# A change to a kernel

A Trainium2 kernel in Tile for eight cores. Each change is traced through the code before it is run; then its result is given, and at the end why.

## The inputs

From the reference program:

~~~python
kernel_name = 'mk_adaln_ffn_d1_seqx_r2_a36507'
~~~

The reference program's inputs, by name, type and shape, before any split over the cores:

~~~text
x: bfloat16 [4, 1024, 1024]
fside_BxSxS_0: bfloat16 [4, 1024, 1024]
cond_512: bfloat16 [4, 256]
L0_cond_w: bfloat16 [1024]
L0_cond_u: bfloat16 [1024]
L0_ffn_weight: bfloat16 [1024, 1024]
L0_ffn_bias: bfloat16 [1024]
~~~

## The kernel

This version passes the check below.

~~~python
from contextlib import ExitStack
from concourse import mybir, bass
from concourse.libnrt import PhysicalAddress, logical_to_physical_core_id, get_dma_mask_from_physical
from concourse.masks import make_identity
AF = mybir.ActivationFunctionType
OP = mybir.AluOpType
AX = mybir.AxisListType
ET = mybir.EngineType
BF = mybir.dt.bfloat16
F32 = mybir.dt.float32
CORES = ("core_a", "core_b", "hbm")
NB = 4
ORDER = """
c1 kca0 kcb0 eka0 cpe cw ekva0 c2 ce cs ekb0 c3 wred cu ekvb0 sl2
wsg id0a0 sd0a0 id0b0 c7 sd0b0 kc1 kc2 id10 sl0 c4 wd euk0 c6 in00 sd10
wpe0 c5 wpe1 sn00 wcp1 in10 aek2 ent sn10 wcp0 ek1 cde0 eukvo0 wbc euk1 ek2
ekm1 ekv1 cdo0 lne0 xb10 id01 eukve0 lno0 eukvo1 id11 sd01 rqe0 xb00 rqo0 sd11 cne0
eukve1 cno0 tabS nme0 nmo0 in01 sig3 ekv2 in11 a2a0 id02 sig0 sn01 cde1 sig1 id12
cdo1 g00 in02 kc3 sig2 g10 f0a0 tabE sn11 f0b0 lne1 sd02 lno1 in12 o00 rqe1
cne1 snd00 rqo1 sd12 cno1 nme1 xb12 aek3 f1a0 nmo1 a2a1 sn02 euk2 f1b0 xb01 o10
ek3 cde2 g01 snd10 id03 cdo2 lne2 g11 eukve2 rqe2 id13 f0a1 sn12 lno2 rqo2 xb11
f0b1 sd03 f1a1 sl3 eukvo2 o01 cne2 sd13 euk3 snd01 cno2 nme2 ekv3 nmo2 f1b1 o11
a2a2 cde3 xb13 cdo3 snd11 lne3 eukve3 in03 lno3 g02 xb02 in13 g12 rqe3 rqo3 xb03
f0a2 sn03 f0b2 eukvo3 sn13 o02 f1a2 snd02 cne3 cno3 nme3 nmo3 f1b2 a2a3 o12 snd12
g03 g13 wm f0xa3 f0xb3 f0ya3 o0x3 f0yb3 snd0x3 f1xa3 o0y3 f1xb3 snd0y3 f1ya3 o1x3 f1yb3
snd1x3 o1y3 snd1y3
""".split()
ENGINE = """
wred:S sl2:S wsg:V sl0:S c4:G wcp1:V wcp0:V eukvo0:G ekv1:V xb10:G eukve0:V eukvo1:V
xb00:G eukve1:G ekv2:G id02:V id12:G g00:V g10:G xb12:G xb01:G g01:V id03:V g11:V
eukve2:V id13:G xb11:G sl3:S eukvo2:G ekv3:G xb13:V eukve3:V g02:V xb02:G g12:V xb03:G
eukvo3:G g03:V g13:V
"""
EUK = 'dass'
INJ_DVE = '23'
K4 = True
XPE = ''
LATE = '123'
WARM = 12
PD = ''
Q2 = ''
E30 = 10686474581524.463
def input_shard_spec():
    return {
        "x": (None, CORES, None),
        "fside_BxSxS_0": (None, None, CORES),
        "L0_cond_w": (CORES,),
        "L0_cond_u": (CORES,),
        "L0_ffn_weight": (CORES, None),
    }
def kernel(tc, ins, outs):
    nc = tc.nc
    V, S, G, T, SP = nc.vector, nc.scalar, nc.gpsimd, nc.tensor, nc.sync
    x, kv, cond = ins["x"], ins["fside_BxSxS_0"], ins["cond_512"]
    w, u = ins["L0_cond_w"], ins["L0_cond_u"]
    wt, bias = ins["L0_ffn_weight"], ins["L0_ffn_bias"]
    out = outs[0]
    groups = [list(range(8))]
    with (
        tc.sbuf_pool(name="const", bufs=1) as cp,
        tc.sbuf_pool(name="work", bufs=2) as wp,
        tc.psum_pool(name="ptr", bufs=2) as ptr,
        tc.psum_pool(name="pu", bufs=2) as pu,
        tc.psum_pool(name="pf", bufs=2) as pf,
        tc.psum_pool(name="po", bufs=2) as po,
    ):
        wall = cp.tile([128, 8, 1024], BF, name="wall")
        arecv = [cp.tile([128, 8, 128], BF, name=f"arecv{b}") for b in range(NB)]
        quarters = {"2": Q2, "3": "01"}
        names = [
            [f"{h}{q}" for h in "01" for q in ("xy" if h in quarters.get(str(b), "") else " ")] for b in range(NB)
        ]
        names = [[nm.strip() for nm in ns] for ns in names]
        pieces = [
            [(512 * int(nm[0]) + 256 * (nm[1:] == "y"), 256 if nm[1:] else 512) for nm in ns] for ns in names
        ]
        orecv = [
            [cp.tile([128, 7, n], BF, name=f"orecv{b}_{lo}") for lo, n in pieces[b]] for b in range(NB)
        ]
        vts = [cp.tile([128, 2, n], BF, name=f"vt{i}") for i, n in enumerate((512, 512, 1024))]
        vt = [vts[0][:, :, :], vts[1][:, :, :], vts[2][:, :, 0:512], vts[2][:, :, 512:1024]]
        xt = [cp.tile([128, 8, 128], BF, name=f"xt{b}") for b in range(NB)]
        xrow = [cp.tile([128, 1024], BF, name=f"xrow{b}") for b in range(NB)]
        wsb = cp.tile([128, 1024], BF, name="wsb")
        condr = cp.tile([NB, 256], BF, name="condr")
        wu = cp.tile([128, 2], BF, name="wu")
        biasb = cp.tile([128, 1024], BF, name="biasb")
        def load_xrow(b):
            SP.dma_start(out=xrow[b][:], in_=x[b])
        with tc.manual_schedule(engines={ET.SP, ET.Activation}):
            for i, (lo, n) in enumerate(((0, 1), (1, 1), (2, 2))):
                SP.dma_start_transpose(out=vts[i][:], in_=kv[lo : lo + n].rearrange("b (m e) c -> (b m) (e c)", e=2))
            for b in range(NB):
                if str(b) not in XPE:
                    SP.dma_start_transpose(out=xt[b][:], in_=x[b])
            S.dma_start(out=condr[:], in_=cond[:, :])
            S.preload_act_table_set("natural_log_exp_and_others")
            S.dma_start(out=wu[:, 0:1], in_=w[:].rearrange("(c o) -> c o", o=1))
            S.dma_start(out=wu[:, 1:2], in_=u[:].rearrange("(c o) -> c o", o=1))
            S.dma_start(out=wsb[:], in_=wt[:, :])
            for b in map(int, XPE):
                load_xrow(b)
            SP.dma_start(out=biasb[:], in_=bias[:].rearrange("(o f) -> o f", o=1).broadcast_to([128, 1024]))
            for b in range(NB):
                if str(b) not in XPE + LATE:
                    load_xrow(b)
        pid = SP.partition_id()
        ident = cp.tile([128, 128], BF, name="ident")
        make_identity(nc, ident[:])
        def small(name, n=NB, p=128):
            return cp.tile([p, n], F32, name=name)
        ones, sums, sdiag = small("ones", 128, NB), small("sums", 1, NB), small("sdiag", NB, NB)
        tf, dec, dec2, fac, lnfac, cap, lnf, lna = (small(n) for n in ("tf", "dec", "dec2", "fac", "lnfac", "cap", "lnf", "lna"))
        half1, slackb, uf, eu, kcap, ew, e1, tiny, thirty, lnhalf, asum, al2 = (
            small(n, 1) for n in ("half1", "slackb", "uf", "eu", "kcap", "ew", "e1", "tiny", "thirty", "lnhalf", "asum", "al2")
        )
        diag = [cp.tile([128, 128], BF, name=f"diag{b}") for b in range(NB)]
        power = [ident, diag[0]] + [cp.tile([128, 128], BF, name=f"power{i}") for i in (2, 3) if K4]
        dec4 = small("dec4")
        sgn = cp.tile([128, 1024], BF, name="sgn")
        wdiag = cp.tile([128, 128], BF, name="wdiag")
        wmine = cp.tile([128, 1024], BF, name="wmine")
        dummy = cp.tile([128, 256], BF, name="dummy")
        xb = [[cp.tile([128, 512], F32, name=f"xb{b}{h}") for h in range(2)] for b in range(NB)]
        aek = {}
        for b in map(int, INJ_DVE):
            aek[b] = [cp.tile([128, 513], BF, name=f"aek{b}{e}") for e in range(2)]
            G.memset(aek[b][0][:, 512:513], 0.0)
            G.memset(aek[b][1][:, 0:1], 0.0)
        engine = {n: {"S": S, "V": V, "G": G}[e] for n, e in (p.split(":") for p in ENGINE.split())}
        st = [dict(v=vt[b]) for b in range(NB)]
        g = {}
        ops = {}
        with (
            tc.manual_schedule(engines={ET.Activation, ET.PE, ET.DVE, ET.Pool, ET.SP}),
            ExitStack() as stack,
        ):
            def ent():
                cc = g["cc"] = stack.enter_context(
                    tc.collective(
                        replica_groups=groups,
                        shared_outs=[wall[:]] + [t[:] for t in arecv] + [t[:] for ts in orecv for t in ts],
                        sems=1 + NB + sum(len(p) for p in pieces) + 3,
                    )
                )
                g["sw"], g["sa"], g["so"], g["loc"] = cc.sems[0], cc.sems[1 : 1 + NB], cc.sems[1 + NB : -3], cc.sems[-3:]
            sent = []
            def warm(n, pool=po, **kw):
                ps = pool.tile([128, 512], F32, **kw) if kw else pool.tile([128, 512], F32, name="pout")
                for _ in range(n):
                    T.matmul(ps[:, 0:256], dummy[:, 0:128], dummy[:], start=True, stop=True)
            def c1():
                V.tensor_reduce(sums[:], condr[:], AX.X, OP.add)
                V.tensor_scalar(sdiag[:], ident[0:NB, 0:NB], sums[:, 0:1], None, OP.mult)
            def cpe():
                g["pc"] = pu.tile([128, NB], F32, name="pc", tag="u")
                T.matmul(g["pc"][:], ones[:], sdiag[:], start=True, stop=True)
            def cw():
                S.activation(ew[:], wu[:, 0:1], AF.Exp)
                S.activation(e1[:], ew[:], AF.Exp, scale=-1.0, bias=lnhalf[:, 0:1])
            def c2():
                V.tensor_scalar(tf[:], g["pc"][:], -1.0, 80.0, OP.mult, OP.min)
            def ce():
                S.activation(tf[:], tf[:], AF.Exp)
            def c3():
                V.tensor_scalar(tf[:], tf[:], 1.0, None, OP.add)
                V.reciprocal(tf[:], tf[:])
                V.tensor_scalar(dec[:], tf[:], 1.0, e1[:, 0:1], OP.add, OP.mult)
                V.tensor_scalar(diag[0][:], ident[:], dec[:, 0:1], None, OP.mult)
                V.tensor_tensor(dec2[:], dec[:], dec[:], OP.mult)
                if K4:
                    V.tensor_scalar(power[2][:], ident[:], dec2[:, 0:1], None, OP.mult)
                    V.tensor_scalar(power[3][:], ident[:], dec2[:, 0:1], dec[:, 0:1], OP.mult, OP.mult)
                    V.tensor_tensor(dec4[:], dec2[:], dec2[:], OP.mult)
            def cs():
                V.tensor_copy(uf[:], wu[:, 1:2])
                V.tensor_scalar(slackb[:], uf[:], -1.0, 30.0, OP.mult, OP.add)
                V.tensor_scalar(kcap[:], slackb[:], 30.0, 88.0, OP.max, OP.min)
            def cu():
                S.activation(eu[:], uf[:], AF.Exp)
            def c4():
                eng = engine["c4"]
                eng.tensor_scalar(fac[:], tf[:], 0.2, 0.8, OP.mult, OP.add)
                eng.tensor_scalar(cap[:], fac[:], 1e8, None, OP.mult)
                for b in range(1, NB):
                    eng.tensor_scalar(diag[b][:], ident[:], dec[:, b : b + 1], None, OP.mult)
            def c7():
                S.activation(lnf[:], tf[:], AF.Ln, scale=0.5, bias=half1[:, 0:1])
            def c6():
                V.tensor_scalar(lna[:], lnf[:], ew[:, 0:1], None, OP.subtract)
            def c5():
                S.activation(lnfac[:], fac[:], AF.Ln)
            def wred():
                if engine["wred"] is S:
                    S.activation(wmine[:], wsb[:], AF.Abs, accum_out=asum[:, 0:1])
                else:
                    V.tensor_reduce(asum[:], wsb[:], AX.X, OP.add, apply_absolute_value=True)
            def wsg():
                engine["wsg"].tensor_scalar(sgn[:], wsb[:], 0.0, 0.5, OP.is_ge, OP.subtract)
            def wd():
                V.tensor_scalar(al2[:], asum[:], 2.0 / 1024.0, None, OP.mult)
                V.tensor_scalar(wdiag[:], ident[:], al2[:, 0:1], None, OP.mult)
            def wpe(h):
                g[h] = po.tile([128, 512], F32, name="pout")
                for i in range(4):
                    cb = h * 4 + i
                    T.matmul(g[h][:, i * 128 : (i + 1) * 128], sgn[:, cb * 128 : (cb + 1) * 128], wdiag[:], start=True, stop=True)
            def wcp(h):
                cols = slice(h * 512, (h + 1) * 512)
                if engine[f"wcp{h}"] is S:
                    S.activation(wmine[:, cols], g[h][:], AF.Copy)
                else:
                    V.tensor_copy(wmine[:, cols], g[h][:])
            def wbc():
                cc = g["cc"]
                inc = cc.remote_dma_broadcast_einops(wall[:], wmine[:], remote_sem=g["sw"], repeat="R p f -> S p R f")
                cc.wait_inc(g["sw"], inc, acquire=[wall[:]])
            def sig_t(b):
                pt = st[b]["sigt"] = ptr.tile([128, 8, 128], BF, name="pt")
                for j in range(8):
                    T.transpose(pt[:, j, :], xrow[b][:, j * 128 : (j + 1) * 128], ident[:])
            def sigmoid(b):
                S.activation(xt[b][:], st[b]["sigt"][:] if str(b) in XPE else xt[b][:], AF.Sigmoid)
            def kc0(h):
                kc = st[0][f"kc{h}"] = cp.tile([128, 2, 256], BF, name=f"kc0{h}")
                V.tensor_scalar(kc[:], vt[0][:, :, 256 * h : 256 * h + 256], 30.0, None, OP.min)
            def ek0(h):
                ek = st[0][f"ek{h}"] = cp.tile([128, 2, 256], BF, name=f"ek0{h}")
                S.activation(ek[:], st[0][f"kc{h}"][:], AF.Exp)
            def ekv0(h):
                if h == 0:
                    st[0]["ekv"] = wp.tile([128, 2, 512], BF, name="ekv")
                cols = slice(256 * h, 256 * h + 256)
                V.tensor_tensor(st[0]["ekv"][:, :, cols], st[0][f"ek{h}"][:], st[0]["v"][:, :, cols], OP.mult)
            def id00(h):
                ea, eb = st[0]["ek0"], st[0].get("ek1")
                up = st[0][f"ud0{h}"] = pu.tile([128, 512], F32, name="up", tag="u")
                cur = ea if h == 0 else eb
                T.matmul(up[:, 0:256], ident[:], cur[:, 0, :], start=True, stop=False)
                if h == 1:
                    T.matmul(up[:, 0:1], diag[0][:], ea[:, 1, 255:256], start=False, stop=False)
                T.matmul(up[:, 1:256], diag[0][:], cur[:, 1, 0:255], start=False, stop=True)
            def sd00(h):
                a2 = dec2[:, 0:1].broadcast_to([128, 256])
                if h == 0:
                    st[0]["rd0"] = wp.tile([128, 512], BF, name="rd0")
                res = st[0]["rd0"]
                cols = slice(256 * h, 256 * h + 256)
                V.tensor_tensor_scan(
                    res[:, cols], a2, st[0][f"ud0{h}"][:, 0:256], 0.0 if h == 0 else res[:, 255:256], OP.mult, OP.add
                )
            def id10():
                ea, eb = st[0]["ek0"], st[0]["ek1"]
                up = st[0]["ud1"] = pu.tile([128, 512], F32, name="up", tag="u")
                T.matmul(up[:, 0:256], ident[:], ea[:, 1, :], start=True, stop=False)
                T.matmul(up[:, 256:512], ident[:], eb[:, 1, :], start=False, stop=False)
                T.matmul(up[:, 0:255], diag[0][:], ea[:, 0, 1:256], start=False, stop=False)
                T.matmul(up[:, 255:511], diag[0][:], eb[:, 0, :], start=False, stop=True)
            def by4(t):
                return [t[:, r % 2, r // 2 :: 2] for r in range(4)]
            def mac(out_ap, i, src, start=False, stop=False):
                T.matmul(out_ap, power[i][:], src, start=start, stop=stop)
            def k4_id00(h):
                xs = by4(st[0][f"ek{h}"])
                up = st[0][f"ud0{h}"] = pu.tile([128, 512], F32, name="up", tag="u")
                mac(up[:, 0:128], 0, xs[0], start=True)
                if h == 1:
                    before = by4(st[0]["ek0"])
                    for i in (1, 2, 3):
                        mac(up[:, 0:1], i, before[4 - i][:, 127:128])
                for i in (1, 2, 3):
                    mac(up[:, 1:128], i, xs[4 - i][:, 0:127], stop=i == 3)
            def k4_sd00(h):
                if h == 0:
                    st[0]["rd0"] = wp.tile([128, 512], BF, name="rd0")
                res = st[0]["rd0"]
                V.tensor_tensor_scan(
                    res[:, 128 * h : 128 * h + 128],
                    dec4[:, 0:1].broadcast_to([128, 128]),
                    st[0][f"ud0{h}"][:, 0:128],
                    0.0 if h == 0 else res[:, 127:128],
                    OP.mult,
                    OP.add,
                )
            def k4_id10():
                xa, xc = by4(st[0]["ek0"]), by4(st[0]["ek1"])
                up = st[0]["ud1"] = pu.tile([128, 512], F32, name="up", tag="u")
                mac(up[:, 0:128], 0, xa[3], start=True)
                mac(up[:, 128:256], 0, xc[3])
                for i in (1, 2, 3):
                    mac(up[:, 0:127], i, xa[i - 1][:, 1:128])
                    mac(up[:, 127:255], i, xc[i - 1], stop=i == 3)
            def k4_inject(back):
                xs = by4(st[0]["ekv"])
                up = st[0][f"un{back}"] = pu.tile([128, 512], F32, name="up", tag="u")
                mac(up[:, 0:256], 0, xs[3 if back else 0], start=True)
                for i in (1, 2, 3):
                    if back:
                        mac(up[:, 0:255], i, xs[i - 1][:, 1:256], stop=i == 3)
                    else:
                        mac(up[:, 1:256], i, xs[4 - i][:, 0:255], stop=i == 3)
            def k4_scan(nm, back):
                res = st[0][f"r{nm}{back}"] = wp.tile([128, 512], BF, name=f"r{nm}{back}")
                step = -1 if back else 1
                V.tensor_tensor_scan(
                    res[:, 0:256][:, ::step],
                    dec4[:, 0:1].broadcast_to([128, 256]),
                    st[0][f"u{nm}{back}"][:, 0:256][:, ::step],
                    0.0,
                    OP.mult,
                    OP.add,
                )
            def k4_combine(nm, e):
                ctr = st[0]["euk"][:, e, :] if nm == "d" else st[0][f"eukv{e}"][:]
                ps = st[0][f"c{nm}{e}"] = pf.tile([128, 512], F32, name="ps", tag="f")
                mac(ps[:], 0, ctr, start=True)
                for r in (e, e + 2):
                    o = ps[:, r // 2 :: 2]
                    for i in (1, 2):
                        if nm == "n":
                            mac(o, abs(r - i), by4(st[0]["ekv"])[i])
                        else:
                            mac(o[:, 0:128], abs(r - i), by4(st[0]["ek0"])[i])
                            mac(o[:, 128:256], abs(r - i), by4(st[0]["ek1"])[i])
                    mac(o, r, st[0][f"r{nm}0"][:, 0:256])
                    mac(o, 3 - r, st[0][f"r{nm}1"][:, 0:256], stop=r == e + 2)
            def front_kc(b):
                st[b]["kc"] = wp.tile([128, 2, 512], BF, name="kc")
                V.tensor_scalar(st[b]["kc"][:], st[b]["v"][:], kcap[:, 0:1] if EUK[b] == "a" else 30.0, None, OP.min)
            def front_ek(b):
                st[b]["ek"] = st[b]["E"] = wp.tile([128, 2, 512], BF, name="E")
                S.activation(st[b]["ek"][:], st[b]["kc"][:], AF.Exp)
            def front_ekm(b):
                st[b]["ek"] = wp.tile([128, 2, 512], BF, name="ekm", bufs=1)
                V.tensor_scalar(st[b]["ek"][:], st[b]["E"][:], E30, None, OP.min)
            def front_aek(b):
                S.activation(aek[b][0][:, 0:512], st[b]["kc"][:, 0, :], AF.Exp, bias=lna[:, b : b + 1])
                S.activation(aek[b][1][:, 1:513], st[b]["kc"][:, 1, :], AF.Exp, bias=lna[:, b : b + 1])
            def front_ekv(b):
                st[b]["ekv"] = wp.tile([128, 2, 512], BF, name="ekv")
                engine[f"ekv{b}"].tensor_tensor(st[b]["ekv"][:], st[b]["ek"][:], st[b]["v"][:], OP.mult)
            def front_sl(b):
                st[b]["sl"] = wp.tile([128, 2, 512], F32, name="slack", bufs=2)
                if engine[f"sl{b}"] is V:
                    V.tensor_scalar(st[b]["sl"][:], st[b]["v"][:], uf[:, 0:1], 30.0, OP.add, OP.min)
                else:
                    S.activation(st[b]["sl"][:], st[b]["v"][:], AF.Relu, scale=-1.0, bias=slackb[:, 0:1])
            def front_euk(b):
                st[b]["euk"] = wp.tile([128, 2, 512], BF, name="euk")
                if EUK[b] == "a":
                    V.tensor_scalar(st[b]["euk"][:], st[b]["E"][:], eu[:, 0:1], E30, OP.mult, OP.min)
                elif engine[f"sl{b}"] is V:
                    S.activation(st[b]["euk"][:], st[b]["sl"][:], AF.Exp)
                else:
                    S.activation(st[b]["euk"][:], st[b]["sl"][:], AF.Exp, scale=-1.0, bias=thirty[:, 0:1])
            def front_eukv(b, e):
                st[b][f"eukv{e}"] = wp.tile([128, 512], BF, name=f"eukv{e}")
                engine[f"eukv{'eo'[e]}{b}"].tensor_tensor(st[b][f"eukv{e}"][:], st[b]["euk"][:, e, :], st[b]["v"][:, e, :], OP.mult)
            SRC = {"d": "ek", "n": "ekv"}
            def inject(b, nm, back):
                if b == 0 and (nm == "d" or K4):
                    return (k4_id10() if K4 else id10()) if nm == "d" else k4_inject(back)
                d, src = diag[b][:], st[b][SRC[nm]]
                if nm == "d" and b in aek:
                    up = st[b][f"u{nm}{back}"] = wp.tile([128, 512], BF, name=f"ub{back}")
                    eng = engine[f"id{back}{b}"]
                    if back:
                        eng.tensor_tensor(up[:], src[:, 1, :], aek[b][0][:, 1:513], OP.add)
                    else:
                        eng.tensor_tensor(up[:], src[:, 0, :], aek[b][1][:, 0:512], OP.add)
                    return
                up = pu.tile([128, 512], F32, name="up", tag="u")
                if not back:
                    T.matmul(up[:], ident[:], src[:, 0, :], start=True, stop=False)
                    T.matmul(up[:, 1:512], d, src[:, 1, 0:511], start=False, stop=True)
                else:
                    T.matmul(up[:], ident[:], src[:, 1, :], start=True, stop=False)
                    T.matmul(up[:, 0:511], d, src[:, 0, 1:512], start=False, stop=True)
                st[b][f"u{nm}{back}"] = up
            def scan(b, nm, back):
                if b == 0 and K4:
                    return k4_scan(nm, back)
                a2 = dec2[:, b : b + 1].broadcast_to([128, 512])
                up = st[b][f"u{nm}{back}"]
                res = wp.tile([128, 512], BF, name=f"r{nm}{back}")
                if not back:
                    V.tensor_tensor_scan(res[:], a2, up[:], 0.0, OP.mult, OP.add)
                else:
                    V.tensor_tensor_scan(res[:, ::-1], a2, up[:, ::-1], 0.0, OP.mult, OP.add)
                st[b][f"r{nm}{back}"] = res
            def combine(b, nm, e):
                if b == 0 and K4:
                    return k4_combine(nm, e)
                d = diag[b][:]
                ctr = st[b]["euk"][:, e, :] if nm == "d" else st[b][f"eukv{e}"][:]
                fe, bo = st[b][f"r{nm}0"], st[b][f"r{nm}1"]
                onto = nm == "d" and str(b) in PD
                if onto:
                    ps = st[b][f"pd{e}"]
                else:
                    ps = pf.tile([128, 512], F32, name="ps", tag="f")
                    T.matmul(ps[:], ident[:], ctr, start=True, stop=False)
                T.matmul(ps[:], d if e else ident[:], fe[:], start=False, stop=False, skip_group_check=onto)
                T.matmul(ps[:], ident[:] if e else d, bo[:], start=False, stop=True, skip_group_check=onto)
                st[b][f"c{nm}{e}"] = ps
            def centre(b, e):
                ps = st[b][f"pd{e}"] = pf.tile([128, 512], F32, name="ps", tag="f")
                src = st[b]["sl"][:, e, :]
                if engine[f"sl{b}"] is V:
                    S.activation(ps[:], src, AF.Exp)
                else:
                    S.activation(ps[:], src, AF.Exp, scale=-1.0, bias=thirty[:, 0:1])
            def ln(b, e):
                st[b][f"ln{e}"] = wp.tile([128, 512], F32, name=f"ln{e}", bufs=1)
                S.activation(st[b][f"ln{e}"][:], st[b][f"cd{e}"][:], AF.Ln, bias=tiny[:, 0:1])
            def rq(b, e):
                st[b][f"rq{e}"] = wp.tile([128, 512], BF, name=f"rq{e}")
                S.activation(st[b][f"rq{e}"][:], st[b][f"ln{e}"][:], AF.Exp, scale=-1.0, bias=lnfac[:, b : b + 1])
            def num(b, e):
                if "at" not in st[b]:
                    st[b]["at"] = wp.tile([128, 8, 128], BF, name="at")
                atv = st[b]["at"][:].rearrange("c s q -> c (s q)").rearrange("c (m e) -> c e m", e=2)
                V.scalar_tensor_tensor(atv[:, e, :], st[b][f"rq{e}"][:], cap[:, b : b + 1], st[b][f"cn{e}"][:], OP.min, OP.mult)
            def a2a(b):
                cc, sa = g["cc"], g["sa"]
                inc = cc.remote_dma_broadcast_einops(arecv[b][:], st[b]["at"][:], remote_sem=sa[b], rearrange="R p S q -> S p R q")
                cc.wait_inc(sa[b], inc, acquire=[arecv[b][:]])
                if b == 0:
                    for c in map(int, LATE):
                        G.memset(xrow[c][0:1, 0:1], 0.0)
                        load_xrow(c)
            def xbias(b, h):
                cols = slice(h * 512, (h + 1) * 512)
                engine[f"xb{h}{b}"].tensor_tensor(xb[b][h][:], xrow[b][:, cols], biasb[:, cols], OP.add)
            def gate(b, h):
                st[b][f"am{h}"] = wp.tile([128, 4, 128], BF, name=f"am{h}")
                blk = slice(4 * h, 4 * h + 4)
                engine[f"g{h}{b}"].tensor_tensor(st[b][f"am{h}"][:], arecv[b][:, blk, :], xt[b][:, blk, :], OP.mult)
            def ffn(b, i, part):
                lo, n = pieces[b][i]
                if part == 0:
                    st[b][f"po{i}"] = po.tile([128, 512], F32, name="pout")
                for r in range(4 * part, 4 * part + 4):
                    T.matmul(
                        st[b][f"po{i}"][:, 0:n],
                        st[b][f"am{part}"][:, r % 4, :],
                        wall[:, lo // 128 : (lo + n) // 128, r * 128 : (r + 1) * 128],
                        start=r == 0,
                        stop=r == 7,
                    )
            def ffn_out(b, i):
                lo, n = pieces[b][i]
                h, c = lo // 512, lo % 512
                ob = st[b][f"ob{i}"] = cp.tile([128, n], BF, name=f"ob{b}_{i}")
                V.tensor_tensor(ob[:], st[b][f"po{i}"][:, 0:n], xb[b][h][:, c : c + n], OP.add)
            def send(b, i):
                lo, n = pieces[b][i]
                cc, so, loc = g["cc"], g["so"], g["loc"]
                k = len(sent)
                sem, ob, dst_t = so[sum(len(p) for p in pieces[:b]) + i], st[b][f"ob{i}"], orecv[b][i]
                for arm in tc.SwitchCoreId([ET.Pool], n=128):
                    rank = arm.logical % 8
                    base = arm.logical - rank
                    node = arm.node_id_4
                    if rank == 0:
                        inc = 0
                        for r in range(1, 8):
                            src = logical_to_physical_core_id(base + r, node)
                            inc += bin(get_dma_mask_from_physical(src, arm.pa.phys)).count("1")
                        cc.wait_entry_barrier(synchronizes=[])
                        cc.wait_inc(sem, inc, acquire=[dst_t[:]])
                    else:
                        dst = PhysicalAddress.from_phys(logical_to_physical_core_id(base, node), node_id=node)
                        mask = get_dma_mask_from_physical(arm.pa.phys, dst.phys)
                        if k >= 3:
                            settle(k - 3, mask)
                        cc.remote_dma(
                            dst_t[:, rank - 1, :],
                            ob[:],
                            remote_sem=sem,
                            pid=dst.pnc,
                            routing_id=dst.rid,
                            dma_engine_mask=mask,
                            local_sem=loc[k % 3],
                        )
                sent.append(ob)
                ov = out[b].rearrange("(r q) o -> q r o", q=128)[:, :, lo : lo + n]
                with tc.If(pid == 0):
                    SP.dma_start(out=ov[:, 0, :], in_=ob[:])
                    SP.dma_start(out=ov[:, 1:8, :], in_=dst_t[:])
            def settle(k, mask):
                g["cc"].wait_inc(g["loc"][k % 3], bin(mask).count("1"), block_collective=True)
            def settle_all():
                for arm in tc.SwitchCoreId([ET.Pool], n=128):
                    rank = arm.logical % 8
                    if rank:
                        dst = PhysicalAddress.from_phys(
                            logical_to_physical_core_id(arm.logical - rank, arm.node_id_4), node_id=arm.node_id_4
                        )
                        mask = get_dma_mask_from_physical(arm.pa.phys, dst.phys)
                        for k in range(len(sent) - 3, len(sent)):
                            settle(k, mask)
            for f in (c1, cpe, cw, c2, ce, c3, cs, cu, c4, c5, c6, c7, wred, wsg, wd, wbc, ent):
                ops[f.__name__] = f
            ops["wm"] = lambda: warm(WARM, pu, name="up", tag="u")
            ops["tabS"] = lambda: S.preload_act_table_set("sigmoid_and_others")
            ops["tabE"] = lambda: S.preload_act_table_set("natural_log_exp_and_others")
            def add(name, f, *args):
                ops[name] = lambda: f(*args)
            for h in range(2):
                add(f"wpe{h}", wpe, h)
                add(f"wcp{h}", wcp, h)
                for nm, f in (("kc", kc0), ("ek", ek0), ("ekv", ekv0), ("id0", k4_id00 if K4 else id00), ("sd0", k4_sd00 if K4 else sd00)):
                    add(f"{nm}{'ab'[h]}0", f, h)
            for b in range(NB):
                for nm, f in (
                    ("kc", front_kc), ("ek", front_ek), ("ekv", front_ekv),
                    ("ekm", front_ekm), ("aek", front_aek), ("sl", front_sl), ("euk", front_euk), ("X", sig_t), ("sig", sigmoid), ("a2a", a2a),
                ):
                    add(f"{nm}{b}", f, b)
                for h in range(2):
                    e = "eo"[h]
                    for nm in "dn":
                        add(f"i{nm}{h}{b}", inject, b, nm, h)
                        add(f"s{nm}{h}{b}", scan, b, nm, h)
                        add(f"c{nm}{e}{b}", combine, b, nm, h)
                    for nm, f in (("eukv", front_eukv), ("ln", ln), ("rq", rq), ("nm", num)):
                        add(f"{nm}{e}{b}", f, b, h)
                    for nm, f in (("g", gate), ("xb", xbias)):
                        add(f"{nm}{h}{b}", f, b, h)
                    add(f"pd{e}{b}", centre, b, h)
                for i, nm in enumerate(names[b]):
                    add(f"o{nm}{b}", ffn_out, b, i)
                    add(f"snd{nm}{b}", send, b, i)
                    add(f"f{nm}a{b}", ffn, b, i, 0)
                    add(f"f{nm}b{b}", ffn, b, i, 1)
            V.memset(dummy[:], 0.0)
            V.memset(lnhalf[:], -0.6931471805599453)
            V.memset(tiny[:], 1e-19)
            V.memset(half1[:], 0.5)
            V.memset(thirty[:], 30.0)
            V.memset(ones[:], 1.0)
            warm(14)
            for name in ORDER:
                ops[name]()
            settle_all()
~~~

## The check

Each version is built for the chip and then run in the instruction-level simulator with its race detector on. The run must end, and the outputs must be finite and agree with the reference within bounds. A version can fail by a data race, a semaphore race, a deadlock, NaN or inf, wrong values, a read of memory that it has not written, or a refusal by the build. The simulator fills memory that was never written with NaN and refuses most reads of bytes that still belong to an earlier tile. Tile gives a tile its slot at its first write; tiles of one tag take their slots in the order in which the code first writes them, while other ready work may be reordered; a deadlock over slots is found when the kernel is built.

## Change 1, to the kernel above

~~~diff
--- before.py
+++ after.py
@@ -11,34 +11,34 @@
 CORES = ("core_a", "core_b", "hbm")
 NB = 4
 ORDER = """
-c1 kca0 kcb0 eka0 cpe cw ekva0 c2 ce cs ekb0 c3 wred cu ekvb0 sl2
-wsg id0a0 sd0a0 id0b0 c7 sd0b0 kc1 kc2 id10 sl0 c4 wd euk0 c6 in00 sd10
-wpe0 c5 wpe1 sn00 wcp1 in10 aek2 ent sn10 wcp0 ek1 cde0 eukvo0 wbc euk1 ek2
-ekm1 ekv1 cdo0 lne0 xb10 id01 eukve0 lno0 eukvo1 id11 sd01 rqe0 xb00 rqo0 sd11 cne0
-eukve1 cno0 tabS nme0 nmo0 in01 sig3 ekv2 in11 a2a0 id02 sig0 sn01 cde1 sig1 id12
-cdo1 g00 in02 kc3 sig2 g10 f0a0 tabE sn11 f0b0 lne1 sd02 lno1 in12 o00 rqe1
-cne1 snd00 rqo1 sd12 cno1 nme1 xb12 aek3 f1a0 nmo1 a2a1 sn02 euk2 f1b0 xb01 o10
-ek3 cde2 g01 snd10 id03 cdo2 lne2 g11 eukve2 rqe2 id13 f0a1 sn12 lno2 rqo2 xb11
-f0b1 sd03 f1a1 sl3 eukvo2 o01 cne2 sd13 euk3 snd01 cno2 nme2 ekv3 nmo2 f1b1 o11
-a2a2 cde3 xb13 cdo3 snd11 lne3 eukve3 in03 lno3 g02 xb02 in13 g12 rqe3 rqo3 xb03
-f0a2 sn03 f0b2 eukvo3 sn13 o02 f1a2 snd02 cne3 cno3 nme3 nmo3 f1b2 a2a3 o12 snd12
-g03 g13 wm f0xa3 f0xb3 f0ya3 o0x3 f0yb3 snd0x3 f1xa3 o0y3 f1xb3 snd0y3 f1ya3 o1x3 f1yb3
-snd1x3 o1y3 snd1y3
+c1 kca0 kcb0 cw cpe c2 ce cs eka0 c3 ekb0 wred ekva0 sl0 id0a0 wsg
+wd id0b0 sd0a0 wpe0 euk0 ekvb0 id10 sd0b0 kc1 c4 wpe1 c5 kc2 wcp0 sd10 wcp1
+in00 sl2 cu eukvo0 c7 sn00 in10 sn10 ent ek1 ekm1 c6 cde0 ek2 euk1 wbc
+id01 ekv1 lne0 cdo0 sd01 aek2 ekv2 eukve0 id11 rqe0 eukvo1 in01 sd11 lno0 xb10 rqo0
+sn01 cne0 xb00 cno0 tabS nme0 eukve1 nmo0 in11 sig0 a2a0 id02 cde1 sig1 sn11 cdo1
+id12 sig2 g00 in02 sd02 in12 sig3 g10 f0a0 sd12 tabE lne1 f0b0 sn02 lno1 cne1
+rqe1 o00 xb11 cno1 rqo1 nme1 snd00 nmo1 f1a0 euk2 a2a1 sn12 f1b0 sl3 xb13 o10
+euk3 cde2 g01 eukve2 snd10 cdo2 lne2 eukve3 xb02 lno2 xb01 f0a1 eukvo2 rqe2 kc3 cne2
+g11 rqo2 xb12 nme2 cno2 aek3 nmo2 xb03 f0b1 a2a2 eukvo3 ek3 o01 f1a1 id03 pde3
+sd03 snd01 pdo3 f1b1 g02 ekv3 id13 o11 f0a2 snd11 in03 sd13 in13 g12 cde3 sn03
+f0b2 lne3 sn13 rqe3 cdo3 o02 cne3 lno3 snd02 cno3 rqo3 nme3 f1xa2 nmo3 f1xb2 a2a3
+f1ya2 o1x2 f1yb2 snd1x2 o1y2 snd1y2 g03 g13 wm f0xa3 f0xb3 f0ya3 o0x3 f0yb3 snd0x3 f1xa3
+o0y3 f1xb3 snd0y3 f1ya3 o1x3 f1yb3 snd1x3 o1y3 snd1y3
 """.split()
 ENGINE = """
-wred:S sl2:S wsg:V sl0:S c4:G wcp1:V wcp0:V eukvo0:G ekv1:V xb10:G eukve0:V eukvo1:V
-xb00:G eukve1:G ekv2:G id02:V id12:G g00:V g10:G xb12:G xb01:G g01:V id03:V g11:V
-eukve2:V id13:G xb11:G sl3:S eukvo2:G ekv3:G xb13:V eukve3:V g02:V xb02:G g12:V xb03:G
-eukvo3:G g03:V g13:V
+wred:S sl0:S wsg:V c4:G wcp0:S wcp1:S sl2:V eukvo0:G ekv1:V ekv2:G eukve0:V eukvo1:V
+xb10:G xb00:G eukve1:G id02:V id12:G g00:V g10:G xb11:G sl3:S xb13:G g01:V eukve2:V
+eukve3:V xb02:V xb01:G eukvo2:V g11:V xb12:G xb03:G eukvo3:V id03:V g02:V ekv3:G id13:V
+g12:G g03:V g13:V
 """
 EUK = 'dass'
 INJ_DVE = '23'
 K4 = True
 XPE = ''
 LATE = '123'
-WARM = 12
-PD = ''
-Q2 = ''
+WARM = 7
+PD = '3'
+Q2 = '1'
 E30 = 10686474581524.463
 def input_shard_spec():
     return {
@@ -81,7 +81,7 @@
         vt = [vts[0][:, :, :], vts[1][:, :, :], vts[2][:, :, 0:512], vts[2][:, :, 512:1024]]
         xt = [cp.tile([128, 8, 128], BF, name=f"xt{b}") for b in range(NB)]
         xrow = [cp.tile([128, 1024], BF, name=f"xrow{b}") for b in range(NB)]
-        wsb = cp.tile([128, 1024], BF, name="wsb")
+        wsb = wp.tile([128, 1024], BF, name="wsb", tag="at")
         condr = cp.tile([NB, 256], BF, name="condr")
         wu = cp.tile([128, 2], BF, name="wu")
         biasb = cp.tile([128, 1024], BF, name="biasb")
@@ -117,7 +117,7 @@
         diag = [cp.tile([128, 128], BF, name=f"diag{b}") for b in range(NB)]
         power = [ident, diag[0]] + [cp.tile([128, 128], BF, name=f"power{i}") for i in (2, 3) if K4]
         dec4 = small("dec4")
-        sgn = cp.tile([128, 1024], BF, name="sgn")
+        sgn = wp.tile([128, 1024], BF, name="sgn", tag="euk")
         wdiag = cp.tile([128, 128], BF, name="wdiag")
         wmine = cp.tile([128, 1024], BF, name="wmine")
         dummy = cp.tile([128, 256], BF, name="dummy")
@@ -229,7 +229,7 @@
                 S.activation(ek[:], st[0][f"kc{h}"][:], AF.Exp)
             def ekv0(h):
                 if h == 0:
-                    st[0]["ekv"] = wp.tile([128, 2, 512], BF, name="ekv")
+                    st[0]["ekv"] = wp.tile([128, 2, 512], BF, name="ekv", bufs=3)
                 cols = slice(256 * h, 256 * h + 256)
                 V.tensor_tensor(st[0]["ekv"][:, :, cols], st[0][f"ek{h}"][:], st[0]["v"][:, :, cols], OP.mult)
             def id00(h):
@@ -337,7 +337,7 @@
                 S.activation(aek[b][0][:, 0:512], st[b]["kc"][:, 0, :], AF.Exp, bias=lna[:, b : b + 1])
                 S.activation(aek[b][1][:, 1:513], st[b]["kc"][:, 1, :], AF.Exp, bias=lna[:, b : b + 1])
             def front_ekv(b):
-                st[b]["ekv"] = wp.tile([128, 2, 512], BF, name="ekv")
+                st[b]["ekv"] = wp.tile([128, 2, 512], BF, name="ekv", bufs=3)
                 engine[f"ekv{b}"].tensor_tensor(st[b]["ekv"][:], st[b]["ek"][:], st[b]["v"][:], OP.mult)
             def front_sl(b):
                 st[b]["sl"] = wp.tile([128, 2, 512], F32, name="slack", bufs=2)
@@ -346,7 +346,7 @@
                 else:
                     S.activation(st[b]["sl"][:], st[b]["v"][:], AF.Relu, scale=-1.0, bias=slackb[:, 0:1])
             def front_euk(b):
-                st[b]["euk"] = wp.tile([128, 2, 512], BF, name="euk")
+                st[b]["euk"] = wp.tile([128, 2, 512], BF, name="euk", tag="euk")
                 if EUK[b] == "a":
                     V.tensor_scalar(st[b]["euk"][:], st[b]["E"][:], eu[:, 0:1], E30, OP.mult, OP.min)
                 elif engine[f"sl{b}"] is V:
@@ -418,7 +418,7 @@
                 S.activation(st[b][f"rq{e}"][:], st[b][f"ln{e}"][:], AF.Exp, scale=-1.0, bias=lnfac[:, b : b + 1])
             def num(b, e):
                 if "at" not in st[b]:
-                    st[b]["at"] = wp.tile([128, 8, 128], BF, name="at")
+                    st[b]["at"] = wp.tile([128, 8, 128], BF, name="at", tag="at")
                 atv = st[b]["at"][:].rearrange("c s q -> c (s q)").rearrange("c (m e) -> c e m", e=2)
                 V.scalar_tensor_tensor(atv[:, e, :], st[b][f"rq{e}"][:], cap[:, b : b + 1], st[b][f"cn{e}"][:], OP.min, OP.mult)
             def a2a(b):
~~~

### Trace

1. The diff, hunk by hunk.
 - `ORDER`: new order; adds `pde3`, `pdo3`, `f1xa2`, `f1ya2`, `o1x2`, `snd1x2` and their partners.
 - `ENGINE`: `wcp0`/`wcp1` move to S, `sl2` to V; several `xb`, `eukv`, `g`, `id` moves.
 - `WARM` 7, `PD = '3'`, `Q2 = '1'`: warm-up length, the batch-3 centre in PSUM, batch 2 in three pieces (semaphores, `orecv`, `po` slots).
 - `wsb`: from `cp` to `wp`, tag `at`.
 - `sgn`: from `cp` to `wp`, tag `euk`.
 - `ekv`: `bufs=3` at both tile calls.
 - `euk` and `at`: explicit tags, the same as their default names.

2. Names first: does every op named exist, with an engine where one is looked up? `quarters = {"2": Q2, "3": "01"}` gives batch 2 the names `0`, `1x`, `1y`, pieces (0,512), (512,256), (768,256). `ORDER` has `f0a2 f0b2 o02 snd02`, then `f1xa2 f1xb2 f1ya2 o1x2 f1yb2 snd1x2 o1y2 snd1y2`, all registered by the `names[b]` loop. Every lookup by name (`c4`, `wred`, `wsg`, `wcp0/1`, `sl0/2/3`, `ekv1-3`, the eukv, xb and g entries, `id02/12/03/13`) has an `ENGINE` entry. No name is missing.

3. Piece indices. Pieces total 2+2+3+4 = 11, so `sems=1 + NB + 11 + 3` = 19, and `cc.sems[1 + NB : -3]` holds 11. `send(2,2)` uses index 4+2 = 6; `send(3,0)` uses 7; the last uses 10. Local semaphores go `k % 3` with `settle(k - 3, mask)` first; k = 0 to 2 skip it, k = 6 settles 3, k = 10 settles 7, and `settle_all` takes 8, 9, 10. Each reuse is preceded by its settle. For o1y2: lo = 768, h = 1, c = 256, `xb[2][1][:, 256:512]`, wall blocks 6 to 8. In bounds and disjoint.

4. `wsb` under tag `at`, two slots. First writes: wsb (DMA), at0 (`nme0`), at1 (`nme1`), at2, at3. wsb is read by `wred` on S and `wsg` on V, both far before `nme1`. at2 takes at0's slot and at3 takes at1's, as the two-slot pairing had it. Can at2 be written while another core's copy of at0 is still being read? `nme2` follows `g01` and `g11` on V, and these wait on `arecv[1]`, hence on every core's `a2a1`. Each Pool issues `a2a1` after its `wait_inc(sa[0])`, which counts this core's at0. at3 stands likewise behind `g02` on V. So the remote reads are over on that chain too.

5. `sgn` under tag `euk`: first writes sgn (`wsg`), euk0, euk1, euk2, euk3. euk1 needs sgn's slot, last read by `wpe1`; `wpe1` stands before `euk1`. euk2 needs euk0 free: `cde0`, `cdo0`, `eukvo0`, `eukve0` all precede. euk3 needs euk1 free: `cdo1`, `eukvo1`, `eukve1` precede. Both shapes are 2048 bytes per partition. A cycle would need a reader placed after the taker, and there is none.

6. Other `wp` tags. ekv with three slots: ekv3 takes ekv0's, last read in `cno0`. Slack: sl0, sl2, sl3; sl3 takes sl0's, read by `euk0` earlier. E: E3 takes E1's, read by `ekm1` and `euk1` earlier. eukve3 needs eukve1 free: `cne1` is earlier, and eukvo3 likewise follows `cno1`. rd and rn of batch 3 take batch 1's, last read in `cdo1` and `cno1`. The single ln slots: `lne3` follows `rqe2`, `lno3` follows `rqo2`. Space: minus 2048 for wsb, minus 2048 for sgn, plus 2048 for ekv; the orecv and ob totals are unchanged. The sum falls.

7. PSUM `pu`, two slots: pc, id0a0, id0b0, id10, in00, in10, id01, id11, in01, in11, in02, in12, in03, in13, wm. id10 needs `sd0a0` done: it is earlier. in01 needs `sd01`: earlier. in02 and in12 stand open together; they need `sn01` and `sn11`, both earlier. in03 needs `sn02`, in13 `sn12`, wm `sn03`: all earlier.

8. PSUM `po`: warm, g0, g1, then the pieces. `f0a0` needs `wcp0`; `f0a1` needs `o00`; `f0a2` needs `o01`; `f1xa2` needs `o11`; `f1ya2` needs `o02`; `f0xa3` needs `o1x2`; `f0ya3` needs `o1y2`. Each stands before its taker.

9. PSUM `pf`: ..., cne2, cno2, pde3, pdo3, cne3, cno3. pde3 needs `nme2`, pdo3 needs `nmo2`, cne3 needs `lne3`, cno3 needs `lno3`; `ORDER` places `lne3` before `cne3` and `lno3` before `cno3`. No slot wait points forward.

10. The PD path. `centre` runs `S.activation(ps[:], src, AF.Exp, scale=-1.0, bias=thirty[:, 0:1])` into fp32 PSUM, then `combine` runs two matmuls with `start=False`. Does the first add or overwrite? The Trainium skill's PSUM page states that ScalarE writes leave the written-bits alone and that such a matmul adds only where the bit is set, and warns against nonzero seeds. Here both pf banks were last used by `cne2` and `cno2`, whose `T.matmul(ps[:], ident[:], ctr, start=True, stop=False)` covers all 512 columns on 128 partitions. No later `start=True` touches these banks before `cde3`/`cdo3`, since only tag `f` lives in `pf`. The bits stand set everywhere, so both matmuls add. `skip_group_check=onto` covers the missing start. The seed equals exp(min(v+u, 30)), the value that `euk3` would have given.

11. Values of the moved work. `sl2` on V writes min(v+uf, 30), and `front_euk` then takes the plain `AF.Exp` branch, consistent. `uf` comes from `cs`, earlier. `wcp0/1` on S copy PSUM to `wmine` after `wred` left its scratch there on the same engine; Tile orders the overlap. `wd` has `asum` from `wred`. `aek2` follows `c6`, which follows `c7`; `c5` follows `c4`; `rqe0` follows `c5`; `euk1` follows `cu`; `cde3` follows `sd03` and `sd13`; `id03` follows `aek3` and `ek3`.

12. Pool operands: `c4`, the xb ops, `eukvo0`, `eukve1`, `ekv2`, `ekv3`, `g10`, `g12` all read and write SBUF, so the ban on PSUM for GpSimd is kept. `xb11`, `xb13`, `xb01`, `xb02`, `xb12`, `xb03` come after `a2a0`, which loads those xrow tiles, and each precedes its `o` op.

13. Pool order across cores: snd00, a2a1, snd10, a2a2, snd01, snd11, snd02, a2a3, snd1x2. Rank 0 waits in a send only for pieces whose a2a it has already issued: `snd01` needs a2a1, `snd02` needs a2a2 and `g12`, both earlier on Pool. All cores share the order, so no circle forms.

14. Weighing. No slot, semaphore or data wait points forward, and no operand breaks an engine rule. The riskiest new access is the accumulation onto the ScalarE-written centre, closed by the full-width `start=True` matmul of `cne2`/`cno2` in the same two banks. The remaining doubt lies in the behaviour around `skip_group_check`, which is not printed. The forecast is that the version passes.

Verdict before the run: it passes the check (chance of passing: 84 in 100).

### Result

The version passed the check.

## Why change 1 passed

A near version deadlocked:

~~~text
concourse.bass_interp.DeadlockException: Deadlock detected!
Tile ekv_385 (needed by I-386, InstTensorTensor from kernel.py::341) is waiting for a slot of tag 'ekv' (without tag= or offset=, a tile's tag is its name) of pool 'work' (bufs=2); all of that tag's slots are held by ekv_252, ekv_365.
Tile up_410 (needed by I-411, InstMatmult from kernel.py::377) is waiting for a slot of tag 'u' of pool 'pu' (bufs=2); all of that tag's slots are held by up_369, up_380.
[cut]
~~~

From that version to this one (the hunks that bear on the fault; 5 others are left out):

~~~diff
--- before.py
+++ after.py
@@ -12,23 +12,23 @@
 NB = 4
 ORDER = """
-c1 kca0 kcb0 eka0 cpe cw ekva0 c2 ce cs ekb0 c3 cu wred wsg c7
-wd id0a0 ekvb0 sd0a0 id0b0 sl2 sl0 wpe1 id10 sd0b0 euk0 c4 kc1 wpe0 wcp1 sd10
-wcp0 kc2 in00 ek1 c6 eukve0 sn00 cde0 ek2 kc3 ent ekm1 ekv1 lne0 in10 eukvo0
-wbc euk1 id01 euk2 ekv2 sn10 c5 eukvo1 cdo0 sd01 rqe0 id11 xb10 aek2 sd11 cne0
-eukvo2 lno0 nme0 in01 rqo0 cno0 sn01 eukve2 tabS xb00 nmo0 in11 id02 sn11 cde1 sig0
-a2a0 cdo1 sig3 sd02 id12 sig1 in02 g00 sd12 in12 sig2 g10 f0a0 eukve1 tabE sn02
-f0b0 lne1 rqe1 o00 xb11 f1a0 lno1 sn12 snd00 cne1 rqo1 xb03 cno1 nme1 aek3 nmo1
-f1b0 xb01 a2a1 o10 ek3 cde2 ekv3 snd10 cdo2 lne2 id03 g01 rqe2 sd03 cne2 g11
-lno2 rqo2 id13 f0a1 xb13 f0b1 sd13 xb02 cno2 o01 snd01 f1a1 nme2 nmo2 f1b1 a2a2
-sl3 in03 xb12 pde3 o11 in13 euk3 snd11 cde3 g02 lne3 g12 rqe3 sn03 f0a2 pdo3
-f0b2 eukve3 sn13 cdo3 eukvo3 o02 cne3 lno3 snd02 cno3 rqo3 nme3 f1xa2 nmo3 f1ya2 a2a3
-f1xb2 f1yb2 o1x2 g03 snd1x2 g13 o1y2 wm f0xa3 f0xb3 snd1y2 f0ya3 o0x3 f0yb3 snd0x3 f1xa3
-o0y3 f1ya3 snd0y3 f1xb3 f1yb3 o1x3 o1y3 snd1x3 snd1y3
+c1 kca0 kcb0 cw cpe c2 ce cs eka0 c3 ekb0 wred ekva0 sl0 id0a0 wsg
+wd id0b0 sd0a0 wpe0 euk0 ekvb0 id10 sd0b0 kc1 c4 wpe1 c5 kc2 wcp0 sd10 wcp1
+in00 sl2 cu eukvo0 c7 sn00 in10 sn10 ent ek1 ekm1 c6 cde0 ek2 euk1 wbc
+id01 ekv1 lne0 cdo0 sd01 aek2 ekv2 eukve0 id11 rqe0 eukvo1 in01 sd11 lno0 xb10 rqo0
+sn01 cne0 xb00 cno0 tabS nme0 eukve1 nmo0 in11 sig0 a2a0 id02 cde1 sig1 sn11 cdo1
+id12 sig2 g00 in02 sd02 in12 sig3 g10 f0a0 sd12 tabE lne1 f0b0 sn02 lno1 cne1
+rqe1 o00 xb11 cno1 rqo1 nme1 snd00 nmo1 f1a0 euk2 a2a1 sn12 f1b0 sl3 xb13 o10
+euk3 cde2 g01 eukve2 snd10 cdo2 lne2 eukve3 xb02 lno2 xb01 f0a1 eukvo2 rqe2 kc3 cne2
+g11 rqo2 xb12 nme2 cno2 aek3 nmo2 xb03 f0b1 a2a2 eukvo3 ek3 o01 f1a1 id03 pde3
+sd03 snd01 pdo3 f1b1 g02 ekv3 id13 o11 f0a2 snd11 in03 sd13 in13 g12 cde3 sn03
+f0b2 lne3 sn13 rqe3 cdo3 o02 cne3 lno3 snd02 cno3 rqo3 nme3 f1xa2 nmo3 f1xb2 a2a3
+f1ya2 o1x2 f1yb2 snd1x2 o1y2 snd1y2 g03 g13 wm f0xa3 f0xb3 f0ya3 o0x3 f0yb3 snd0x3 f1xa3
+o0y3 f1xb3 snd0y3 f1ya3 o1x3 f1yb3 snd1x3 o1y3 snd1y3
 """.split()
 ENGINE = """
-wred:S wsg:V sl2:V sl0:S c4:G wcp1:S wcp0:S eukve0:G ekv1:V eukvo0:G ekv2:V eukvo1:G
-xb10:G eukvo2:G eukve2:G xb00:G id02:G id12:G g00:V g10:G eukve1:V xb11:G xb03:G xb01:G
-ekv3:V id03:V g01:V g11:G id13:V xb13:G xb02:G sl3:V xb12:G g02:V g12:G eukve3:G
-eukvo3:G g03:V g13:V
+wred:S sl0:S wsg:V c4:G wcp0:S wcp1:S sl2:V eukvo0:G ekv1:V ekv2:G eukve0:V eukvo1:V
+xb10:G xb00:G eukve1:G id02:V id12:G g00:V g10:G xb11:G sl3:S xb13:G g01:V eukve2:V
+eukve3:V xb02:V xb01:G eukvo2:V g11:V xb12:G xb03:G eukvo3:V id03:V g02:V ekv3:G id13:V
+g12:G g03:V g13:V
 """
 EUK = 'dass'
@@ -230,5 +230,5 @@
             def ekv0(h):
                 if h == 0:
-                    st[0]["ekv"] = wp.tile([128, 2, 512], BF, name="ekv")
+                    st[0]["ekv"] = wp.tile([128, 2, 512], BF, name="ekv", bufs=3)
                 cols = slice(256 * h, 256 * h + 256)
                 V.tensor_tensor(st[0]["ekv"][:, :, cols], st[0][f"ek{h}"][:], st[0]["v"][:, :, cols], OP.mult)
@@ -338,5 +338,5 @@
                 S.activation(aek[b][1][:, 1:513], st[b]["kc"][:, 1, :], AF.Exp, bias=lna[:, b : b + 1])
             def front_ekv(b):
-                st[b]["ekv"] = wp.tile([128, 2, 512], BF, name="ekv")
+                st[b]["ekv"] = wp.tile([128, 2, 512], BF, name="ekv", bufs=3)
                 engine[f"ekv{b}"].tensor_tensor(st[b]["ekv"][:], st[b]["ek"][:], st[b]["v"][:], OP.mult)
             def front_sl(b):
~~~

The place nearest to breaking is `ekv2`, issued before `cno0`, the last reader of ekv0 through `by4(st[0]["ekv"])`. Here `name="ekv", bufs=3` gives ekv0, ekv1 and ekv2 a slot each; only ekv3 reuses one, and `ekv3` stands after `cno0`.

The near version has two slots and `ekv2:V`. By code order ekv_252 and ekv_365 are likely ekv0 and ekv1, and ekv_385 is ekv2. Its V queue has `ekv2` ahead of `sn10` and `sd01`. So ekv2 waits for `cno0`; `cno0` needs `sn10`'s result, and `sn10` stands behind `ekv2`. The PE is stopped as well: up_369 and up_380 are likely in10 and id01, unread while V is held, so up_410 (id11), ahead of `cne0` and `cno0`, gets no slot.

This version also moves `sn10` ahead of `ekv2` and puts ekv2 on Pool; whether two slots would then be enough was not run. The first kernel had two slots too, and was protected by order: `cno0` stands before `ekv2`.

The rule, from the message and the code: a tile waiting for a slot must not stand, on its in-order queue, ahead of work that the slot's last reader needs.

On a chip. No chip run of this version is shown, and a pass in the simulator leaves that open.

The trace in hindsight. The forecast was right. Step 6 decided it with "ekv3 takes ekv0's, last read in `cno0`", though it never named ekv2, the tile that two slots stopped in the near version.

Step 4, "after its `wait_inc(sa[0])`", is false: that call only declares a count and holds nothing. On Pool `g10`, which reads arecv[0], stands ahead of `a2a1` and supplies the order; for at3, `a2a2` needs at2, written on V after `g01` and `g11`.

Step 13, "Rank 0 waits in a send", is false: `cc.wait_inc` there holds no engine; SP's later read of `dst_t` does wait.

Step 12, "the xb ops", is false as a Pool list: `xb02:V`. It also leaves out `id12:G`, whose operands are in SBUF.

The pass settles the doubt on `skip_group_check`, an unprinted behaviour, for the simulator only.

To carry over. When a reorder issues a tile's first write before the last read of the tile two back in its tag, count the tag's slots and check whether that last reader depends on anything queued behind the write on the same engine.
